# A change to a kernel

A Trainium2 kernel in raw Bass. Each change is traced through the code before it is run; then its result is given, and at the end why.

## The inputs

From the reference program:

~~~python
kernel_name = 'mk_decoder_preln_d1_seqx_r8_1df686'
~~~

The reference program's inputs, by name, type and shape:

~~~text
x: float32 [8, 128, 512]
ctx_4096: float32 [8, 128, 512]
L0_attn_Wq: float32 [512, 512]
L0_attn_Wk: float32 [128, 512]
L0_attn_Wv: float32 [128, 512]
L0_attn_Wo: float32 [512, 512]
L0_xattn_Wq: float32 [512, 4096]
L0_xattn_Wk: float32 [512, 1024]
L0_xattn_Wv: float32 [512, 1024]
L0_xattn_Wo: float32 [4096, 512]
L0_xattn_q_norm_w: float32 [128]
L0_xattn_k_norm_w: float32 [128]
L0_ffn_weight_q4: int32 [8192, 16]
L0_ffn_weight_scale: float32 [8192, 1]
L0_ffn_bias: float32 [512]
~~~

## The kernel

This version passes the check below. Parts that the changes do not touch are left out, as marked.

~~~python
from contextlib import ExitStack
import concourse.bass as bass
from concourse import mybir
ALU = mybir.AluOpType
ACT = mybir.ActivationFunctionType
AX = mybir.AxisListType
F32 = mybir.dt.float32
F32R = mybir.dt.float32r
BF16 = mybir.dt.bfloat16
I32 = mybir.dt.int32
P = 128
B, S, D = 8, 128, 512
C = D // P
H, KVH, HD = 32, 8, 16
G = H // KVH
HALF = HD // 2
XKVH, XG, XD = 8, 4, 128
# ... lines 18 to 21 left out
def wait(eng, sem, count):
    if not (isinstance(count, int) and count <= 0):
        eng.wait_ge(sem, count)
# ... lines 25 to 29 left out
def f32(ap):
    return ap.bitcast(F32)
# ... lines 32 to 41 left out
def self_attention(nc, mem, io):
# ... lines 43 to 46 left out
    with ExitStack() as ctx:
# ... lines 48 to 56 left out
        wo = [sb(f"a_wo_{x}", [P, G, D], F32R) for x in ("hi", "lo")]
        cos = sb("cos", [P, 2, HD])
        sin = sb("sin", [P, 2, HD])
# ... lines 60 to 62 left out
        moments = sb("a_moments", [P, B, 2])
        rstd = sb("a_rstd", [P, B])
        stats2 = sb("a_stats2", [P, 6])
        moments2 = sb("a_moments2", [P, 2])
        rstd2 = sb("a_rstd2", [P, 1])
        xn = sb("a_xn", [P, D])
        xnT = [sb(f"a_xnT_{x}", [P, C, S], F32R) for x in ("hi", "lo")]
        xn2 = sb("a_xn2", [P, D])
        rot_c = sb("rot_c", [P, H + KVH, HD])
        rot_s = sb("rot_s", [P, H + KVH, HD])
        rot = sb("rot", [P, H + KVH, HD])
        q_stack = sb("q_stack", [P, H, 4, HD], F32R)
        k_stack = sb("k_stack", [P, KVH, 2, 2, HD], F32R)
        qT = sb("a_qT", [P, 4, 2, 2, S], F32R)
        kT = [sb(f"a_kT{i}", [P, KVH // 2, 2, S], F32R) for i in range(2)]
        v_pad = [sb(f"a_v_pad{i}", [P, 2 * (P + HD)]) for i in range(2)]
        v_low = [sb(f"a_v_low{i}", [P, 2 * (P + HD)]) for i in range(2)]
        neg_max = sb("a_neg_max", [P, 2, 2 * G])
        total = sb("a_total", [P, H])
        inv = sb("a_inv", [P, H])
        p = sb("a_p", [P, 2, 512])
        pT = sb("a_pT", [P, UNITS, 512])
        inv_wide = sb("a_inv_wide", [P, G, KVH, HD])
        invT = sb("a_invT", [P, G, S])
        o = invT
        oT = [sb(f"a_oT_{x}", [P, G, S], F32R) for x in ("hi", "lo")]
        acc, xT, cT, ident, minus_half = mem["x"], mem["xT"], mem["cT"], mem["ident"], mem["minus_half"]
# ... lines 90 to 96 left out
        (xnT_ps, q_ps, kv_ps, qTu_ps, qTt_ps, kT_ps, s_ps, pT_ps, pv_ps, invT_ps, y_ps, x2T_ps) = signals(
            "xnT_ps q_ps kv_ps qTu_ps qTt_ps kT_ps s_ps pT_ps pv_ps invT_ps y_ps x2T_ps")
        exp_done, xn_hi, q_hi, qT_sb, kT1_sb, invT_sb, o_hi, x2_hi = signals("exp_done xn_hi q_hi qT_sb kT1_sb invT_sb o_hi x2_hi")
        (stats_ok, moments_ok, xn_ok, w_hi, w_lo, wo_hi, wo_lo, xn_lo, max_ok, q_roped, k_roped, v_ok, q_lo) = signals(
            "stats_ok moments_ok xn_ok aw_hi aw_lo awo_hi awo_lo xn_lo max_ok q_roped k_roped v_ok q_lo")
        (pT_sb, kT0_sb, inv_ok, wide_ok, o_ok, o_lo, acc_ok, stats2_ok, moments2_ok, xn2_ok, x2_lo) = signals(
            "pT_sb kT0_sb inv_ok wide_ok o_ok o_lo acc_ok stats2_ok moments2_ok xn2_ok x2_lo")
        (zeroed, consts, var_eps, rstd_ok, var2_eps, rstd2_ok, q_rot, k_rot, k_hi, k_lo, ctx_hi, ctx_lo) = signals(
            "zeroed consts var_eps rstd_ok var2_eps rstd2_ok q_rot k_rot k_hi k_lo ctx_hi ctx_lo")
        wkv_hi, wkv_lo, ident_ok, triangle = signals("awkv_hi awkv_lo ident_ok triangle")
        xw_in, xw_hi, xw_lo, norm_in, scale_ok = signals("xw_in xw_hi xw_lo norm_in scale_ok")
        block = ctx.enter_context(nc.Block())
        def total_columns(k):
            h = k // UNITS_PER_HALF
            if k in LOWER:
                return [G * (4 * c + 2 * r + h) + 2 * m for c in range(2) for m in range(2) for r in range(2)]
            return [G * (4 * (TILE[k] % 2) + 2 * r + h) + 2 * m + 1 for m in range(2) for r in range(2)]
# ... lines 114 to 116 left out
        def _(sp):
            sp.dma_start(acc[:, 0:2, :], io["x"][0:2].rearrange("b s d -> s b d")).then_inc(x0_in, 16)
# ... lines 119 to 123 left out
            sp.dma_start(acc[:, 2:B, :], io["x"][2:B].rearrange("b s d -> s b d")).then_inc(x_in, 16)
# ... lines 125 to 130 left out
                    sp.dma_start(norm_w[:, 0:1], io["q_norm"]).then_inc(norm_in, 16)
                    sp.dma_start(norm_w[:, 1:2], io["k_norm"]).then_inc(norm_in, 16)
                    sp.wait_ge(wo_lo, 1)
                    sp.wait_ge(wkv_lo, 1)
                    sp.dma_start(raw_kv[:].rearrange("p c n -> p (c n)"), io["x_wkv"][0]).then_inc(xw_in, 16)
                    sp.dma_start(raw_qo[:].rearrange("p c n -> p (c n)"), io["x_wq"][0]).then_inc(xw_in, 16)
        @block.gpsimd
        def _(pool):
            pool.memset(minus_half[:], -0.5).then_inc(zeroed, 1)
            pool.memset(ident[:], 0.0).then_inc(zeroed, 1)
            pool.wait_ge(zeroed, 2)
            pool.affine_select(out=ident[:], in_=ident[:], compare_op=ALU.not_equal, fill=1.0, base=0,
                               pattern=[[-1, P]], channel_multiplier=1).then_inc(ident_ok, 1)
            lower, upper = p[:, 0, :], p[:, 1, :]
            pool.memset(p[:], 0.0).then_inc(zeroed, 1)
            pool.wait_ge(zeroed, 3)
            for i, scratch in enumerate((lower, upper)):
                pool.affine_select(out=scratch, in_=scratch, compare_op=ALU.is_ge, fill=NEG, base=-E * i,
                                   pattern=[[0, 8], [-1, E]], channel_multiplier=1).then_inc(triangle, 1)
            pool.wait_ge(triangle, 2)
            pool.affine_select(out=upper, in_=upper, compare_op=ALU.is_ge, fill=0.0, base=-E, pattern=[[0, 8 * E]],
                               channel_multiplier=1).then_inc(triangle, 1)
            pool.wait_ge(triangle, 3)
            pool.tensor_tensor(mask[:].rearrange("p t k -> p (t k)"), lower, upper, ALU.add).then_inc(consts, 1)
            pool.wait_ge(ident_ok, 1)
            pool.tensor_copy(ident16[:], ident[:]).then_inc(consts, 1)
            pool.wait_ge(moments_ok, 1)
            pool.tensor_scalar(rstd[:, 0:2], moments[:, 0:2, 1], LN_EPS, None, ALU.add).then_inc(var_eps, 1)
            pool.wait_ge(var_eps, 1)
            pool.tensor_tensor(rstd[:, 0:2], rstd[:, 0:2], minus_half[:, 0:2], ALU.pow).then_inc(rstd_ok, 1)
            pool.wait_ge(wkv_hi, 1)
            pool.tensor_tensor(wkv[1][:], raw_kv[:], f32(wkv[0][:]), ALU.subtract).then_inc(wkv_lo, 1)
            for t in kT:
                pool.memset(t[:].bitcast(F32), 0.0).then_inc(zeroed, 1)
            for t in v_pad + v_low:
                pool.memset(t[:], 0.0).then_inc(zeroed, 1)
            def rotate_queries(m):
                pool.wait_ge(q_roped, m + 1)
                wait(pool, q_lo, m)
                pool.tensor_tensor(rot[:, 0:H, :], rot_c[:, 0:H, :], rot_s[:, 0:H, :], ALU.add).then_inc(q_rot, 1)
            def rotate_keys(m):
                pool.wait_ge(k_roped, m + 1)
                wait(pool, kT_ps, m)
                pool.tensor_tensor(rot[:, H:, :], rot_c[:, H:, :], rot_s[:, H:, :], ALU.add).then_inc(k_rot, 1)
                c, s, keys = (t[:, H:, :].unsqueeze(2).broadcast_to([P, KVH, 2, HD]) for t in (rot_c, rot_s, rot))
                pool.tensor_tensor(k_stack[:, :, :, 0, :], c, s, ALU.add).then_inc(k_hi, 1)
# ... lines 177 to 187 stand in the diff
                pool.tensor_copy(hi, ctx_raw[:]).then_inc(ctx_hi, 1)
                pool.wait_ge(ctx_hi, n + 1)
                pool.tensor_tensor(lo, ctx_raw[:], f32(hi), ALU.subtract).then_inc(ctx_lo, 1)
            def cross_weights_low(i):
                w, raw = ((wkv, raw_kv), (wq, raw_qo))[i]
                pool.wait_ge(xw_hi, i + 1)
# ... lines 194 to 219 stand in the diff
                act.wait_ge(xnT_ps, m + 1)
                act.activation(xnT[0][:], ps_t[:], ACT.Copy).then_inc(xn_hi, 1)
            def queries_high(m):
                act.wait_ge(q_rot, m + 1)
                wait(act, qTu_ps, 2 * m)
                wait(act, qTt_ps, 2 * m)
                act.activation(q_stack[:, :, 0:2, :], rot[:, 0:H, :].unsqueeze(2).broadcast_to([P, H, 2, HD]),
                               ACT.Copy).then_inc(q_hi, 1)
            def query_tiles(m, i):
                act.wait_ge((qTu_ps, qTt_ps)[i % 2], 2 * m + i // 2 + 1)
                act.activation(qT[:, i], (ps_t if i % 2 else ps_u)[:], ACT.Copy).then_inc(qT_sb, 1)
            def key_tiles(m):
                act.wait_ge(kT_ps, m + 1)
                act.activation(kT[m % 2][E:P, :, 1, :], ps_w[E:P, :].rearrange("p (h s) -> p h s", s=S), ACT.Copy).then_inc(kT1_sb, 1)
            def exps(n, k):
                act.wait_ge(max_ok, UNITS * n + k + 1)
                wait(act, pT_ps, UNITS * n + k - 1)
                if k == 0:
                    wait(act, inv_ok, n)
                width = E if k in LOWER else S
                for t, at in enumerate(total_columns(k)):
                    e = act.activation(p[:, k % 2, t * width:(t + 1) * width], ps_s[k % 2][:, t * width:(t + 1) * width], ACT.Exp,
                                       bias=neg_max[:, k % 2, t:t + 1], accum_out=total[:, at:at + 1])
                e.then_inc(exp_done, 1)
            def inverse_transposed(n):
                act.wait_ge(invT_ps, n + 1)
                wait(act, o_lo, n)
                act.activation(invT[:], ps_u[:], ACT.Copy).then_inc(invT_sb, 1)
            def output_high(n):
                act.wait_ge(o_ok, n + 1)
                act.activation(oT[0][:], o[:], ACT.Copy).then_inc(o_hi, 1)
            def x2_high(n):
                act.wait_ge(x2T_ps, n + 1)
                act.activation(xT[0][:, :, n * S:(n + 1) * S], ps_t[:].rearrange("p (c s) -> p c s", c=C),
                               ACT.Copy).then_inc(x2_hi, 1)
            xn_high(0)
            act.wait_ge(wkv_in, 16)
            act.activation(wkv[0][:], raw_kv[:], ACT.Copy).then_inc(wkv_hi, 1)
            for n in range(-1, B + 1):
                now, after = 0 <= n < B, n + 1 < B
                if after:
                    queries_high(n + 1)
                if now:
                    exps(n, 3)
                if n + 2 < B:
                    xn_high(n + 2)
                if now:
                    exps(n, 4)
                if after:
                    query_tiles(n + 1, 0)
                    key_tiles(n + 1)
                if now:
                    exps(n, 5)
                if after:
# ... lines 274 to 277 left out
                if now:
                    inverse_transposed(n)
                if after:
                    exps(n + 1, 0)
                if now:
                    output_high(n)
                if after:
                    exps(n + 1, 1)
                    query_tiles(n + 1, 3)
                    exps(n + 1, 2)
        @block.vector
        def _(dve):
            def normalised(m):
                dve.wait_ge(rstd_ok, 1 if m < 2 else 2)
                wait(dve, xnT_ps, m)
                dve.tensor_scalar(xn[:], acc[:, m, :], moments[:, m, 0:1], rstd[:, m:m + 1],
                                  ALU.subtract, ALU.mult).then_inc(xn_ok, 1)
            def xn_low(m):
                dve.wait_ge(xn_hi, m + 1)
                dve.tensor_tensor(xnT[1][:], ps_t[:].rearrange("p (c s) -> p c s", c=C), f32(xnT[0][:]),
                                  ALU.subtract).then_inc(xn_lo, 1)
            def rope(source, lo, hi, which, done):
                rows = source.rearrange("p (h d) -> p h d", d=HD)
                def table(t, a, b):
                    return t[:, which, a:b].unsqueeze(1).broadcast_to([P, hi - lo, b - a])
                dve.tensor_tensor(rot_c[:, lo:hi, :], rows, table(cos, 0, HD), ALU.mult)
                dve.tensor_tensor(rot_s[:, lo:hi, 0:HALF], rows[:, :, HALF:], table(sin, 0, HALF), ALU.mult)
                dve.tensor_tensor(rot_s[:, lo:hi, HALF:], rows[:, :, 0:HALF], table(sin, HALF, HD),
                                  ALU.mult).then_inc(done, 1)
            def rope_queries(m):
                dve.wait_ge(q_ps, m + 1)
                wait(dve, q_rot, m)
                rope(ps_u[:], 0, H, 0, q_roped)
            def rope_keys(m):
                dve.wait_ge(kv_ps, m + 1)
                wait(dve, k_hi, m)
                rope(ps_w[:, 0:KVH * HD], H, H + KVH, 1, k_roped)
            def pad_values(m):
                if m < 2:
                    dve.wait_ge(zeroed, 9)
                wait(dve, pv_ps, 2 * m - 2)
                rows = ps_w[:, KVH * HD:2 * KVH * HD].rearrange("p (h c r d) -> p h c r d", h=2, c=2, r=2)
                spread = v_pad[m % 2][:].rearrange("p (h w) -> p h w", h=2)[:, :, 0:P].rearrange("p h (t w) -> p h t w", t=4)
                dve.tensor_copy(spread[:, :, :, 0:HD], rows.rearrange("p h c r d -> p h (c r) d"))
                for r in range(2):
                    spread = v_low[m % 2][E * r:E * r + E].rearrange("p (h w) -> p h w", h=2)[:, :, 0:P].rearrange(
# ... lines 324 to 333 stand in the diff
                dve.tensor_copy(kT[m % 2][0:E, :, 0, :], ps_w[0:E, :].rearrange("p (h s) -> p h s", s=S)).then_inc(kT0_sb, 1)
            def maxima(n, k):
                dve.wait_ge(s_ps, UNITS * n + k + 1)
                blocks = 8 if k in LOWER else 4
                dve.tensor_reduce(neg_max[:, k % 2, 0:blocks], ps_s[k % 2][:].rearrange("p (t s) -> p t s", t=blocks),
                                  AX.X, ALU.max, negate=True).then_inc(max_ok, 1)
            def probs_transposed(n, k):
                dve.wait_ge(pT_ps, UNITS * n + k + 1)
                wait(dve, pv_ps, 2 * n - 1 + k // UNITS_PER_HALF)
# ... lines 343 to 372 stand in the diff
                                  f32(xT[0][:, :, n * S:(n + 1) * S]), ALU.subtract).then_inc(x2_lo, 1)
            def cross_weights_high(i):
                w, raw = ((wkv, raw_kv), (wq, raw_qo))[i]
                dve.wait_ge(xw_in, 32)
                dve.wait_ge((kv_ps, q_ps)[i], B)
                dve.tensor_copy(w[0][:], raw[:]).then_inc(xw_hi, 1)
            def statistics(rows):
                for b in rows:
                    dve.bn_stats(stats[:, b, :], acc[:, b, :]).then_inc(stats_ok, 1)
            dve.wait_ge(x0_in, 16)
            statistics(range(2))
            dve.wait_ge(stats_ok, 2)
            for b in range(2):
                i = dve.bn_aggr(moments[:, b, :], stats[:, b, :])
            i.then_inc(moments_ok, 1)
            normalised(0)
            for c in range(2):
                half = slice(2 * c, 2 * c + 2)
                dve.wait_ge(wq_in[c], 16)
                dve.tensor_copy(wq[0][:, half, :], raw_qo[:, half, :]).then_inc(w_hi, 1)
                if c == 0:
                    xn_low(0)
                dve.wait_ge(w_hi, c + 1)
                dve.tensor_tensor(wq[1][:, half, :], raw_qo[:, half, :], f32(wq[0][:, half, :]), ALU.subtract).then_inc(w_lo, 1)
            normalised(1)
            dve.wait_ge(tab_in, 32)
            for n in range(-1, B + 1):
                now, after, later = 0 <= n < B, n + 1 < B, n + 2 < B
                if after:
                    rope_queries(n + 1)
                if n == -1:
                    rope_keys(0)
                    pad_values(0)
                    dve.wait_ge(x_in, 16)
                    statistics(range(2, B))
                    dve.wait_ge(stats_ok, B)
                    for b in range(2, B):
                        i = dve.bn_aggr(moments[:, b, :], stats[:, b, :])
                    i.then_inc(moments_ok, 1)
                if now:
# ... lines 413 to 426 stand in the diff
                    key_tiles(n + 1)
                if now:
                    maxima(n, 5)
                if later:
                    xn_low(n + 2)
                if n >= 1:
                    statistics_2(n - 1)
# ... lines 434 to 441 stand in the diff
                    cross_weights_high(1)
                if now:
                    inverse_totals(n)
                    probs_transposed(n, 5)
                if later:
                    rope_keys(n + 2)
                if after:
                    maxima(n + 1, 0)
                if n >= 1:
                    x2_low(n - 1)
                if now:
                    output(n)
                if after:
# ... lines 455 to 462 stand in the diff
            dve.scalar_tensor_tensor(mem["key_scale"][:], norm_w[:, 0:1], float(XD) ** -0.5, norm_w[:, 1:2],
                                     ALU.mult, ALU.mult).then_inc(scale_ok, 1)
        @block.tensor
        def _(pe):
            ident_halves = ident[:].rearrange("p (u q) -> p u q", u=2)
            def xn_transposed(m):
                pe.wait_ge(xn_ok, m + 1)
                wait(pe, xn_lo, m)
                wait(pe, qT_sb, 4 * m - 4)
                for c in range(C):
                    mm = pe.transpose(ps_t[:, c * S:(c + 1) * S], xn[:, c * P:(c + 1) * P], ident[:])
                mm.then_inc(xnT_ps, 1)
            def project_queries(m):
                pe.wait_ge(xn_hi, m + 1)
                pe.wait_ge(xn_lo, m + 1)
                wait(pe, qT_sb, 4 * m - 1)
                wait(pe, invT_sb, m - 1)
                split_matmuls(pe, ps_u[:], [(xnT[0][:, c, :], xnT[1][:, c, :], wq[0][:, c, :], wq[1][:, c, :])
                                            for c in range(C)]).then_inc(q_ps, 1)
            def project_keys_values(m):
                pe.wait_ge(xn_hi, m + 1)
                pe.wait_ge(xn_lo, m + 1)
                wait(pe, kT0_sb, m)
                wait(pe, kT1_sb, m)
                split_matmuls(pe, ps_w[:, 0:2 * KVH * HD],
                              [(xnT[0][:, c, :], xnT[1][:, c, :], wkv[0][:, c, :], wkv[1][:, c, :])
                               for c in range(C)]).then_inc(kv_ps, 1)
            def query_tiles(m, i):
                pe.wait_ge(q_lo, m + 1)
                if i == 1:
                    wait(pe, qT_sb, 4 * m)
                    if m + 1 < B:
                        pe.wait_ge(xn_lo, m + 2)
                if i == 2:
                    pe.wait_ge(qT_sb, 4 * m + 1)
                if i == 3:
                    pe.wait_ge(qT_sb, 4 * m + 2)
                    wait(pe, x2_lo, m - 1)
                tile = ps_t if i % 2 else ps_u
                for h in range(4):
                    pair = q_stack[:, 8 * i + 2 * h:8 * i + 2 * h + 2].rearrange("p h a d -> p (h a d)")
                    mm = pe.transpose(halves_apart(tile, h), f32(pair), ident_halves)
                mm.then_inc((qTu_ps, qTt_ps)[i % 2], 1)
            def key_tiles(m):
                pe.wait_ge(k_lo, m + 1)
                pe.wait_ge(v_ok, m + 1)
                wait(pe, acc_ok, m - 1)
# ... lines 510 to 541 left out
            def values(n, h):
# ... lines 543 to 546 left out
                outs = ps_o[:].rearrange("p (g u s) -> p u g s", g=G, u=2)
                def upper_rows():
                    for t in range(4):
                        at = P * h + 32 * t
                        moving = pT[:, UNITS_PER_HALF * h + t // 2, 256 * (t % 2):256 * (t % 2 + 1)]
                        mm = pe.matmul(outs[32 * t:32 * t + 32, 1], v_pad[n % 2][:, at:at + 32],
                                       moving.rearrange("p (g s) -> p g s", g=G), start=False, stop=False, tile_position=(0, 32 * t))
                    return mm
                def lower_rows():
                    for c in range(2):
                        at = P * h + 64 * c
                        moving = pT[:, LOWER[h], 256 * c:256 * (c + 1)]
                        mm = pe.matmul(outs[64 * c:64 * c + 64, 0], v_low[n % 2][:, at:at + 64],
                                       moving.rearrange("p (g s) -> p g s", g=G), start=h == 0, stop=h == 1, tile_position=(0, 64 * c))
# ... lines 561 to 568 left out
            def inverse_transposed(n):
                pe.wait_ge(wide_ok, n + 1)
# ... lines 571 to 573 left out
                for x in range(G):
                    m, u = x // 2, x % 2
                    out = ps_u[:].rearrange("p (m a u q) -> p m u a q", m=2, a=2, u=2)[:, m, u]
                    mm = pe.transpose(out, inv_wide[:, x].rearrange("p j d -> p (j d)"), ident_halves)
                mm.then_inc(invT_ps, 1)
            def project_output(n):
                pe.wait_ge(wo_lo, 1)
                pe.wait_ge(o_lo, n + 1)
# ... lines 582 to 587 left out
                split_matmuls(pe, ps_w[:], [(oT[0][:, g, :], oT[1][:, g, :], wo[0][:, g, :], wo[1][:, g, :])
                                            for g in range(G)]).then_inc(y_ps, 1)
            def xn2_transposed(n):
                pe.wait_ge(xn2_ok, n + 1)
# ... lines 592 to 596 left out
                for c in range(C):
                    mm = pe.transpose(ps_t[:, c * S:(c + 1) * S], xn2[:, c * P:(c + 1) * P], ident[:])
                mm.then_inc(x2T_ps, 1)
# ... lines 600 to 614 left out
            xn_transposed(1)
            pe.wait_ge(consts, 2)
            for n in range(-1, B):
                now, after, later = 0 <= n < B, n + 1 < B, n + 2 < B
                if n >= 1:
                    project_output(n - 1)
                if now:
                    scores(n, 4)
                if later and n >= 0:
                    xn_transposed(n + 2)
                if now:
                    probs_transposed(n, 2)
                if after:
                    key_tiles(n + 1)
                if now:
                    scores(n, 5)
                    probs_transposed(n, 3)
                if after:
                    query_tiles(n + 1, 0)
                if now:
                    values(n, 0)
                if after:
                    query_tiles(n + 1, 2)
                if now:
                    probs_transposed(n, 4)
                if after:
                    query_tiles(n + 1, 1)
                    scores(n + 1, 0)
                if later:
                    project_keys_values(n + 2)
                if now:
                    probs_transposed(n, 5)
                if n >= 1:
                    xn2_transposed(n - 1)
                if after:
                    scores(n + 1, 1)
                if now:
                    inverse_transposed(n)
                    values(n, 1)
                if later:
                    project_queries(n + 2)
                if after:
                    scores(n + 1, 2)
                    query_tiles(n + 1, 3)
                    probs_transposed(n + 1, 0)
                    probs_transposed(n + 1, 1)
                    scores(n + 1, 3)
            pe.wait_ge(exp_done, UNITS * B)
            pe.wait_ge(ctx_lo, B)
            pe.wait_ge(xw_lo, 2)
            for t, src in enumerate((cT, xT)):
                rows = [s[:].rearrange("p (c s) -> p c s", c=C) if s is cT[i] else s for i, s in enumerate(src)]
                mm = split_matmuls(pe, mem["ps_kv"][:, t * 2 * XD:(t + 1) * 2 * XD],
                                   [(rows[0][:, c, 0:S], rows[1][:, c, 0:S], wkv[0][:, c, :], wkv[1][:, c, :])
                                    for c in range(C)])
            mm.then_inc(mem["kv_ps"], 1)
            project_output(B - 1)
            split_matmuls(pe, mem["ps_q"][:], [(xT[0][:, c, 0:S], xT[1][:, c, 0:S], wq[0][:, c, :], wq[1][:, c, :])
                                               for c in range(C)]).then_inc(mem["q_ps"], 1)
            xn2_transposed(B - 1)
def cross_attention_and_linear(nc, mem, io):
    with ExitStack() as ctx:
        def sb(name, shape, dt=F32):
            return ctx.enter_context(nc.sbuf_tensor(name, shape, dt))
        def split(name, shape):
            return [sb(f"{name}_{x}", shape, F32R) for x in ("hi", "lo")]
        def ps(name):
            return ctx.enter_context(nc.psum_tensor(name, [P, 512], F32))
        def signals(names):
            return [ctx.enter_context(nc.semaphore(name)) for name in names.split()]
        NKV, STEPS, R = 2 * XD, XKVH * B, 32
        LAST = XKVH - 1
        raw_wq, raw_wkv, raw_wo = mem["raw_wq"], mem["raw_wkv"], sb("raw_wo", [P, XG, D])
        wq = [mem["wq"], split("wq1", [P, C, D])]
        wkv = [mem["wkv"], split("wkv1", [P, C, NKV])]
        wo = split("wo", [P, XG, D])
        key_scale = mem["key_scale"]
        rms_eps = sb("rms_eps", [P, XG])
        q_squares, k_squares = sb("q_squares", [P, XG, XD], BF16), sb("k_squares", [P, 2, XD], BF16)
        q_mean, k_mean = sb("q_mean", [P, XG]), sb("k_mean", [P, 2])
        q_rms, k_rms = sb("q_rms", [P, 4, XG]), sb("k_rms", [P, 2])
        k_sb = sb("k_sb", [P, 2, XD])
        qk_blocks = sb("qk_blocks", [P, 4, XG + 2, R])
        qk_raw = [sb(f"qk_raw{i}", [P, 4, XG + 2, R]) for i in range(2)]
        qT, kT = split("qT", [P, XG, S]), split("kT", [P, KV])
        v = [split(f"v{i}", [P, 2, XD]) for i in range(5)]
        neg_max, bias = sb("neg_max", [P, XG]), sb("bias", [P, XG])
        total, inv = sb("total", [P, XG]), sb("inv", [P, XG])
        p = sb("p", [P, XG, KV])
        p_blocks = sb("p_blocks", [P, 8, XG, R])
        pT_hi_sb = sb("pT_hi_sb", [P, 4, 2, XG * R], F32R)
        pT_raw = [sb(f"pT_raw{i}", [P, 4, 2, XG * R], F32R) for i in range(2)]
        oT = split("oT", [P, XG, S])
        packed, scale = raw_wq[:, 0:2, :].bitcast(I32), raw_wq[:, 2:4, :]
        xn = raw_wkv[:].rearrange("p c n -> p (c n)").rearrange("p (t o) -> p t o", o=D)
        weights = [xn, raw_wq[:, 0:2, :]]
        bits = [t.bitcast(I32) for t in weights]
        w = wq[0]
        f_bias = sb("f_bias", [P, D])
        stats, moments, rstd = sb("f_stats", [P, B, 6]), sb("f_moments", [P, B, 2]), sb("f_rstd", [P, B])
        xnT = [[wkv[0][x][:, :, i * S:(i + 1) * S] for x in range(2)] for i in range(2)]
        base, y = (raw_wq[:, 2 * i:2 * i + 2, :] for i in range(2))
        acc, xT, cT, ident, minus_half = mem["x"], mem["xT"], mem["cT"], mem["ident"], mem["minus_half"]
        cT = [t[:].rearrange("p (c s) -> p c s", c=C) for t in cT]
        ps_s = [ps(f"ps_s{i}") for i in range(2)]
        ps_q, ps_kv = mem["ps_q"], mem["ps_kv"]
        ps_o, ps_y = ps("ps_o"), ps("ps_y")
# ... lines 722 to 727 left out
        exp_done, k_mean_ok, v_hi, q_mean_ok, pT_hi, qT_hi, kT_hi, o_hi = signals(
            "b_exp_done k_mean_ok v_hi q_mean_ok pT_hi b_qT_hi b_kT_hi b_o_hi")
        max_ok, bias_ok, inv_ok, p_ok, k_ok, v_lo, pT_lo, qT_lo, kT_lo, acc_ok, o_lo = signals(
# ... lines 731 to 738 left out
        stats_ok, moments_ok, xn_ok, xn_lo, out_ok = signals("f_stats_ok f_moments_ok f_xn_ok f_xn_lo f_out_ok")
        xn_hi, var_eps, rstd_ok, base_ok, xnT_ps, f_ps = signals("f_xn_hi f_var_eps f_rstd_ok f_base_ok f_xT_ps f_ps")
# ... lines 741 to 745 left out
        def _(sp):
# ... lines 747 to 772 left out
            def linear_scales(t):
                for g in range(8):
                    sp.dma_start(scale[16 * g:16 * g + 16, t, :],
                                 io["q4_scale"][8 * t + g:8 * t + g + 1, :].broadcast_to([16, D])).then_inc(scale_in, 16)
# ... lines 777 to 784 left out
            for s in range(STEPS):
# ... lines 786 to 801 left out
                if j + 1 == LAST:
                    if b == 5:
                        sp.wait_ge(wq_lo, 2 * LAST)
                        sp.dma_start(packed, io["q4"].rearrange("t p o -> p t o")).then_inc(packed_in, 16)
                        sp.dma_start(f_bias[:], io["bias"].broadcast_to([P, D])).then_inc(bias_in, 16)
# ... lines 807 to 814 left out
        def _(pool):
            def weights_low(w, raw, rows, hi, lo, count):
                pool.wait_ge(hi, count)
                for c in rows:
                    i = pool.tensor_tensor(w[1][:, c, :], raw[:, c, :], f32(w[0][:, c, :]), ALU.subtract)
# ... lines 820 to 829 left out
            def queries_low(s):
                pool.wait_ge(qT_hi, s + 1)
                pool.tensor_tensor(qT[1][:].rearrange("p g (i c) -> p g i c", i=4),
                                   qk_raw[s % 2][:, :, 0:XG, :].rearrange("p i g c -> p g i c"),
                                   f32(qT[0][:]).rearrange("p g (i c) -> p g i c", i=4), ALU.subtract).then_inc(qT_lo, 1)
            def probs_low(s):
                pool.wait_ge(pT_hi, s + 1)
                raw = pT_raw[s % 2][:].rearrange("p i t x -> p (i t x)")
                pool.tensor_tensor(raw, f32(raw), f32(pT_hi_sb[:].rearrange("p i t x -> p (i t x)")),
                                   ALU.subtract).then_inc(pT_lo, 1)
            def linear_weights(b):
                if b in (1, 3):
# ... lines 842 to 844 left out
                    pool.tensor_tensor(weights[h], weights[h], scale, ALU.subtract).then_inc(weights_ok, 1)
                if b in (2, 4):
                    h = b // 2 - 1
                    pool.wait_ge(w_hi, h + 1)
                    pool.tensor_tensor(w[1][:, 2 * h:2 * h + 2, :], weights[h], f32(w[0][:, 2 * h:2 * h + 2, :]),
                                       ALU.subtract).then_inc(w_lo, 1)
            def row_rstd(b):
                pool.wait_ge(moments_ok, b + 1)
                pool.tensor_scalar(rstd[:, b:b + 1], moments[:, b, 1:2], LN_EPS, None, ALU.add).then_inc(var_eps, 1)
                pool.wait_ge(var_eps, b + 1)
                pool.tensor_tensor(rstd[:, b:b + 1], rstd[:, b:b + 1], minus_half[:, 0:1], ALU.pow).then_inc(rstd_ok, 1)
            def row_and_bias(b):
# ... lines 857 to 861 left out
                pool.tensor_tensor(base[:, b % 2, :], acc[:, b, :], f_bias[:], ALU.add).then_inc(base_ok, 1)
# ... lines 863 to 868 left out
            queries_low(0)
            k_rms_step(2)
            q_rms_step(2)
            for s in range(STEPS):
# ... lines 873 to 881 left out
                if s + 1 < STEPS:
                    queries_low(s + 1)
# ... lines 884 to 903 left out
        def _(act):
# ... lines 905 to 937 left out
            def output_high(s):
                act.wait_ge(o_ps, s + 1)
                act.activation(oT[0][:].rearrange("p g (i c) -> p g i c", i=4),
                               ps_o[:].rearrange("p (i g c) -> p g i c", i=4, g=XG), ACT.Copy).then_inc(o_hi, 1)
# ... lines 942 to 944 left out
            def xn_high(b):
                act.wait_ge(xnT_ps, b + 1)
# ... lines 947 to 994 left out
        def _(dve):
            def biases(s):
                dve.wait_ge(q_rms_ok, s + 1)
                for h in range(2):
# ... lines 999 to 1003 left out
                    for g in range(2 * h, 2 * h + 2):
                        i = dve.tensor_scalar(bias[:, g:g + 1], neg_max[:, g:g + 1], q_rms[:, s % 4, g:g + 1], None, ALU.mult)
                    i.then_inc(bias_ok, 1)
            def probs(s, h):
                two = slice(2 * h, 2 * h + 2)
                dve.wait_ge(exp_done, 2 * s + h + 1)
                dve.reciprocal(inv[:, two], total[:, two]).then_inc(inv_ok, 1)
                dve.wait_ge(inv_ok, 2 * s + h + 1)
                dve.tensor_tensor(p[:, two, :], ps_s[h][:].rearrange("p (g k) -> p g k", g=2),
                                  inv[:, two].unsqueeze(2).broadcast_to([P, 2, KV]), ALU.mult).then_inc(p_ok, 1)
# ... lines 1014 to 1016 left out
            def values_low(s):
                dve.wait_ge(v_hi, s + 1)
                dve.tensor_tensor(v[s % 5][1][:], kv_rows[:, :, XD:], f32(v[s % 5][0][:]), ALU.subtract).then_inc(v_lo, 1)
            def keys_blocked(s):
                dve.wait_ge(k_rms_ok, s + 1)
                dve.tensor_tensor(k_sb[:], kv_rows[:, :, 0:XD], k_rms[:].unsqueeze(2).broadcast_to([P, 2, XD]),
                                  ALU.mult).then_inc(k_ok, 1)
# ... lines 1024 to 1032 left out
            def keys_low(s):
                dve.wait_ge(kT_hi, s + 1)
                dve.scalar_tensor_tensor(kT[1][:].rearrange("p (i t c) -> p i t c", i=4, t=2), qk_raw[s % 2][:, :, XG:, :],
                                         key_scale[:, 0:1], f32(kT[0][:]).rearrange("p (i t c) -> p i t c", i=4, t=2),
                                         ALU.mult, ALU.subtract).then_inc(kT_lo, 1)
            def residual(s):
                b = s % B
                dve.wait_ge(y_ps, s + 1)
                dve.tensor_tensor(acc[:, b, :], ps_y[:], acc[:, b, :], ALU.add).then_inc(acc_ok, 1)
            def output_low(s):
                dve.wait_ge(o_hi, s + 1)
                dve.tensor_tensor(oT[1][:].rearrange("p g (i c) -> p g i c", i=4),
                                  ps_o[:].rearrange("p (i g c) -> p g i c", i=4, g=XG),
                                  f32(oT[0][:]).rearrange("p g (i c) -> p g i c", i=4), ALU.subtract).then_inc(o_lo, 1)
            def linear_bits(b):
# ... lines 1048 to 1052 left out
                if b in (1, 3):
# ... lines 1054 to 1056 left out
                    dve.scalar_tensor_tensor(weights[h], bits[h], 2.0 / 15.0, scale, ALU.mult, ALU.mult).then_inc(product_ok, 1)
            def statistics(b):
                dve.wait_ge(acc_ok, LAST * B + b + 1)
                dve.bn_stats(stats[:, b, :], acc[:, b, :]).then_inc(stats_ok, 1)
                dve.wait_ge(stats_ok, b + 1)
                dve.bn_aggr(moments[:, b, :], stats[:, b, :]).then_inc(moments_ok, 1)
            def normalised(b):
                dve.wait_ge(rstd_ok, b + 1)
                if b == 0:
                    dve.wait_ge(w_lo, 1)
                if b >= 2:
                    dve.wait_ge(xnT_ps, b - 1)
                dve.tensor_scalar(xn[:, b % 2, :], acc[:, b, :], moments[:, b, 0:1], rstd[:, b:b + 1], ALU.subtract,
                                  ALU.mult).then_inc(xn_ok, 1)
            def xn_low_row(b):
                dve.wait_ge(xn_hi, b + 1)
                dve.tensor_tensor(xnT[b % 2][1], ps_xn[:].rearrange("p (c s) -> p c s", c=C), f32(xnT[b % 2][0]),
                                  ALU.subtract).then_inc(xn_lo, 1)
# ... lines 1075 to 1088 left out
            for s in range(STEPS):
                j, b = divmod(s, B)
                biases(s)
                if j == LAST:
                    linear_bits(b)
                    if b >= 4:
                        normalised(b - 4)
                probs(s, 0)
                if j == LAST and b >= 5:
                    output_low(s - 2)
                    probs(s, 1)
                else:
                    probs(s, 1)
                    if s >= 2:
                        output_low(s - 2)
# ... lines 1104 to 1118 left out
            normalised(4)
            output_low(STEPS - 2)
            xn_low_row(4)
            normalised(5)
# ... lines 1123 to 1126 left out
            normalised(6)
            out_row(4)
            output_low(STEPS - 1)
# ... lines 1130 to 1132 left out
            normalised(7)
# ... lines 1134 to 1138 left out
        def _(pe):
# ... lines 1140 to 1167 left out
            def values(s):
                pe.wait_ge(pT_lo, s + 1)
                wait(pe, o_lo, s)
# ... lines 1171 to 1173 left out
            def project_output(s):
                j = s // B
                pe.wait_ge(o_lo, s + 1)
                wait(pe, acc_ok, s)
                pe.wait_ge(wo_lo, j + 1)
                split_matmuls(pe, ps_y[:], [(oT[0][:, g, :], oT[1][:, g, :], wo[0][:, g, :], wo[1][:, g, :])
                                            for g in range(XG)]).then_inc(y_ps, 1)
            def xn_transposed(b):
                pe.wait_ge(xn_ok, b + 1)
                wait(pe, xn_lo, b)
                for c in range(C):
                    start = 2 * P * (c % 2) + c // 2
                    mm = pe.transpose(ps_xn[:, c * S:(c + 1) * S], xn[:, b % 2, start:start + 2 * P - 1:2], ident[:])
                mm.then_inc(xnT_ps, 1)
# ... lines 1188 to 1254 left out
def kernel(**inputs):
# ... lines 1256 to 1259 left out
    inv_freq = (1.0 / np.float32(10000.0) ** (np.arange(0, HD, 2, dtype=np.float32) / np.float32(HD))).astype(np.float32)
# ... lines 1261 to 1263 left out
    key_scale = np.float32(1 / np.sqrt(HD))
    laid = {
        "x": a["x"],
        "ctxT": a["ctx_4096"].reshape(B * S, C, P).transpose(1, 2, 0).reshape(C, P, 2, 512).transpose(0, 2, 1, 3).reshape(2 * C, P, 512),
        "a_wq": a["L0_attn_Wq"].T.reshape(C, P, 2, 4, G, HD).transpose(1, 0, 3, 4, 2, 5).reshape(P, C, D),
        "a_wkv": np.concatenate([a[w].T.reshape(C, P, 2, 4, HD).transpose(1, 0, 3, 2, 4).reshape(P, C, KVH * HD)
                                 for w in ("L0_attn_Wk", "L0_attn_Wv")], 2),
        "a_wo": a["L0_attn_Wo"].T.reshape(2, 2, 2, G, HD, D).transpose(2, 0, 1, 4, 3, 5).reshape(P, G, D),
# ... lines 1272 to 1294 left out
~~~

## The check

Each version is built for the chip and then run in the instruction-level simulator with its race detector on. The run must end, and the outputs must be finite and agree with the reference within bounds. A version can fail by a data race, a semaphore race, a deadlock, NaN or inf, wrong values, a read of memory that it has not written, or a refusal by the build. The simulator fills memory that was never written with NaN and refuses most reads of bytes that still belong to an earlier tile.

## Change 1, to the kernel above

~~~diff
--- before.py
+++ after.py
@@ -177,11 +177,32 @@
                 pool.wait_ge(k_rot, m + 1)
                 pool.wait_ge(k_hi, m + 1)
                 pool.tensor_tensor(k_stack[:, :, :, 1, :], keys, f32(k_stack[:, :, :, 0, :]), ALU.subtract).then_inc(k_lo, 1)
-            def rstd_2(n):
+            def queries_low(m):
+                pool.wait_ge(q_hi, m + 1)
+                pool.tensor_tensor(q_stack[:, :, 2:4, :], rot[:, 0:H, :].unsqueeze(2).broadcast_to([P, H, 2, HD]),
+                                   f32(q_stack[:, :, 0:2, :]), ALU.subtract).then_inc(q_lo, 1)
+            def normalised(m):
+                pool.wait_ge(rstd_ok, 2)
+                wait(pool, xnT_ps, m)
+                pool.tensor_scalar(xn[:], acc[:, m, :], moments[:, m, 0:1], rstd[:, m:m + 1],
+                                   ALU.subtract, ALU.mult).then_inc(xn_ok, 1)
+            def normalised_2(n):
                 pool.wait_ge(moments2_ok, n + 1)
                 pool.tensor_scalar(rstd2[:], moments2[:, 1:2], LN_EPS, None, ALU.add).then_inc(var2_eps, 1)
                 pool.wait_ge(var2_eps, n + 1)
                 pool.tensor_tensor(rstd2[:], rstd2[:], minus_half[:, 0:1], ALU.pow).then_inc(rstd2_ok, 1)
+                pool.wait_ge(rstd2_ok, n + 1)
+                wait(pool, x2T_ps, n)
+                pool.tensor_scalar(xn2[:], acc[:, n, :], moments2[:, 0:1], rstd2[:, 0:1],
+                                   ALU.subtract, ALU.mult).then_inc(xn2_ok, 1)
+            def inverse_wide(n):
+                pool.wait_ge(inv_ok, n + 1)
+                wait(pool, invT_ps, n)
+                pool.tensor_copy(inv_wide[:], inv[:].rearrange("p (j x) -> p x j", x=G).unsqueeze(3)
+                                 .broadcast_to([P, G, KVH, HD])).then_inc(wide_ok, 1)
+            def output_low(n):
+                pool.wait_ge(o_hi, n + 1)
+                pool.tensor_tensor(oT[1][:], o[:], f32(oT[0][:]), ALU.subtract).then_inc(o_lo, 1)
             def context(n):
                 pool.wait_ge(ctx_in, 16 * (n + 1))
                 hi, lo = (cT[i][:, n * 512:(n + 1) * 512] for i in range(2))
@@ -194,26 +215,32 @@
                 pool.tensor_tensor(w[1][:], raw[:], f32(w[0][:]), ALU.subtract).then_inc(xw_lo, 1)
             rotate_queries(0)
             rotate_keys(0)
+            queries_low(0)
             pool.wait_ge(moments_ok, 2)
             pool.tensor_scalar(rstd[:, 2:B], moments[:, 2:B, 1], LN_EPS, None, ALU.add).then_inc(var_eps, 1)
             pool.wait_ge(var_eps, 2)
             pool.tensor_tensor(rstd[:, 2:B], rstd[:, 2:B], minus_half[:, 2:B], ALU.pow).then_inc(rstd_ok, 1)
-            for m in range(1, B + 2):
-                if m < B:
-                    rotate_keys(m)
-                if m <= B:
-                    context(m - 1)
-                if m < B:
-                    rotate_queries(m)
-                if m == 1:
+            for n in range(B + 1):
+                if n + 1 < B:
+                    rotate_keys(n + 1)
+                    rotate_queries(n + 1)
+                if n + 2 < B:
+                    normalised(n + 2)
+                if n + 1 < B:
+                    queries_low(n + 1)
+                if n == 0:
                     pool.wait_ge(wo_in, 16)
                     pool.tensor_copy(wo[0][:], raw_qo[:]).then_inc(wo_hi, 1)
                     pool.wait_ge(wo_hi, 1)
                     pool.tensor_tensor(wo[1][:], raw_qo[:], f32(wo[0][:]), ALU.subtract).then_inc(wo_lo, 1)
-                if m >= B:
-                    cross_weights_low(m - B)
-                if m >= 2:
-                    rstd_2(m - 2)
+                if n >= 1:
+                    normalised_2(n - 1)
+                if n < B:
+                    context(n)
+                    inverse_wide(n)
+                    output_low(n)
+                if n >= B - 1:
+                    cross_weights_low(n - B + 1)
         @block.scalar
         def _(act):
             def xn_high(m):
@@ -324,10 +351,6 @@
                         "p h (c r w) -> p h c r w", c=2, r=2)
                     i = dve.tensor_copy(spread[:, :, :, r, 0:HD], rows[0:E, :, :, r, :])
                 i.then_inc(v_ok, 1)
-            def queries_low(m):
-                dve.wait_ge(q_hi, m + 1)
-                dve.tensor_tensor(q_stack[:, :, 2:4, :], rot[:, 0:H, :].unsqueeze(2).broadcast_to([P, H, 2, HD]),
-                                  f32(q_stack[:, :, 0:2, :]), ALU.subtract).then_inc(q_lo, 1)
             def key_tiles(m):
                 dve.wait_ge(kT_ps, m + 1)
                 dve.wait_ge(kT1_sb, m + 1)
@@ -343,30 +366,21 @@
                 dve.tensor_copy(pT[:, k], ps_pT[k % 2][:]).then_inc(pT_sb, 1)
             def inverse_totals(n):
                 dve.wait_ge(exp_done, UNITS * (n + 1))
+                wait(dve, wide_ok, n)
                 dve.reciprocal(inv[:], total[:]).then_inc(inv_ok, 1)
-                dve.wait_ge(inv_ok, n + 1)
-                wait(dve, invT_ps, n)
-                dve.tensor_copy(inv_wide[:], inv[:].rearrange("p (j x) -> p x j", x=G).unsqueeze(3)
-                                .broadcast_to([P, G, KVH, HD])).then_inc(wide_ok, 1)
             def output(n):
                 dve.wait_ge(invT_sb, n + 1)
                 dve.wait_ge(pv_ps, 2 * (n + 1))
                 dve.tensor_tensor(o[:], ps_o[:].rearrange("p (g s) -> p g s", g=G), invT[:], ALU.mult).then_inc(o_ok, 1)
-            def output_low(n):
-                dve.wait_ge(o_hi, n + 1)
-                dve.tensor_tensor(oT[1][:], o[:], f32(oT[0][:]), ALU.subtract).then_inc(o_lo, 1)
             def residual(n):
                 dve.wait_ge(y_ps, n + 1)
                 dve.tensor_tensor(acc[:, n, :], ps_w[:], acc[:, n, :], ALU.add).then_inc(acc_ok, 1)
             def statistics_2(n):
                 dve.wait_ge(acc_ok, n + 1)
+                wait(dve, xn2_ok, n)
                 dve.bn_stats(stats2[:], acc[:, n, :]).then_inc(stats2_ok, 1)
                 dve.wait_ge(stats2_ok, n + 1)
                 dve.bn_aggr(moments2[:], stats2[:]).then_inc(moments2_ok, 1)
-            def normalised_2(n):
-                dve.wait_ge(rstd2_ok, n + 1)
-                dve.tensor_scalar(xn2[:], acc[:, n, :], moments2[:, 0:1], rstd2[:, 0:1],
-                                  ALU.subtract, ALU.mult).then_inc(xn2_ok, 1)
             def x2_low(n):
                 dve.wait_ge(x2_hi, n + 1)
                 dve.tensor_tensor(xT[1][:, :, n * S:(n + 1) * S], ps_t[:].rearrange("p (c s) -> p c s", c=C),
@@ -413,14 +427,10 @@
                     maxima(n, 3)
                     probs_transposed(n, 0)
                     probs_transposed(n, 1)
-                if later and n >= 0:
-                    normalised(n + 2)
                 if n >= 1:
                     residual(n - 1)
                 if now:
                     maxima(n, 4)
-                if after:
-                    queries_low(n + 1)
                 if now:
                     probs_transposed(n, 2)
                 if after:
@@ -434,8 +444,6 @@
                 if now:
                     probs_transposed(n, 3)
                     probs_transposed(n, 4)
-                if n >= 1:
-                    normalised_2(n - 1)
                 if n == B - 2:
                     cross_weights_high(0)
                 if n == B - 1:
@@ -455,8 +463,6 @@
                     maxima(n + 1, 1)
                 if later:
                     pad_values(n + 2)
-                if now:
-                    output_low(n)
                 if after:
                     maxima(n + 1, 2)
             dve.wait_ge(norm_in, 32)
~~~

### Trace

1. Hunks in order.
 - Hunk 1 (Pool helpers): `rstd_2` becomes `normalised_2`, which also writes `xn2` and `xn2_ok`. Pool gains `queries_low` (`q_stack`, `q_lo`), `normalised` (`xn`, `xn_ok`), `inverse_wide` (`inv_wide`, `wide_ok`) and `output_low` (`oT[1]`, `o_lo`).
 - Hunk 2 (Pool order): the loop over m from 1 to B+1 becomes n from 0 to B, with all pieces reordered. The `wo` split, `context` and `cross_weights_low` move relative to the rest.
 - Hunk 3 (DVE): `queries_low` goes.
 - Hunk 4 (DVE): `inverse_totals` loses the wide copy and its waits on `inv_ok` and `invT_ps`, and gains `wait(dve, wide_ok, n)`. `output_low` and `normalised_2` go. `statistics_2` gains `wait(dve, xn2_ok, n)`.
 - Hunks 5 to 7 (DVE order): the calls of the four moved helpers go. `normalised(0)` and `normalised(1)` stay on DVE.

2. Operand legality. The Trainium skill's PSUM page says GpSimd cannot touch PSUM. The new Pool operands are `rot`, `q_stack`, `acc`, `moments`, `rstd`, `xn`, `moments2`, `rstd2`, `xn2`, `inv`, `inv_wide`, `o` (which is `invT`) and `oT`. All are printed as `sb(...)` buffers or come from `mem` and were already read that way by DVE; `acc` is also a DMA target, so it is in SBUF. No PSUM operand moved.

3. Is `q_stack` overwritten early? For m = 1, Pool waits for `q_hi` 2. ACT's `queries_high(1)` waited for `qTu_ps` 2 and `qTt_ps` 2, so all four tiles of m = 0 were read. The query columns of `rot` are rewritten only after `wait(pool, q_lo, m)`, and `q_lo` m follows `q_hi` m. Both readers are covered.

4. Does `xn_ok`, now raised by two engines, admit an ambiguous wait? DVE raises it to 1 and 2. Pool's `normalised(2)` first meets `wait(pool, xnT_ps, m)` with m = 2, and PE's second transpose follows `xn_ok` 2. The third increment is therefore ordered after the first two, and the same wait protects `xn`. The input row `acc[:, 2]` arrives before `moments_ok` 2, which Pool waited for, because DVE passed `x_in` 16 first.

5. `moments2` and `rstd2`: `statistics_2(1)` waits for `xn2_ok` 1, so Pool has finished reading row 0's moments. Pool rewrites `rstd2` for n = 1 only after `moments2_ok` 2, which follows that same `xn2_ok` 1. `xn2` is held by `wait(pool, x2T_ps, n)`.

6. `inv` and `inv_wide`: for n = 1 DVE waits for `wide_ok` 1 before `reciprocal`, and Pool waits for `inv_ok` 2 and `invT_ps` 1. Both directions have a wait.

7. `oT[1]`: DVE used to run `residual(n - 1)` before `output_low(n)`, so it had seen `y_ps` n. Does Pool still follow it? Pool waits for `o_hi` n+1, ACT for `o_ok` n+1, and DVE's `output(n)` is issued after `residual(n - 1)` waited for `y_ps` n. The chain holds. `invT` itself is rewritten by ACT only after `wait(act, o_lo, n)`.

8. First trips for blocking. Pool calls `queries_low(0)` (`q_hi` 1, which ACT gives from `q_rot` 1), then waits for `moments_ok` 2, which DVE gives in trip -1. At n = 0, `rotate_keys(1)` needs `k_roped` 2 and `kT_ps` 1, `rotate_queries(1)` needs `q_roped` 2, and `normalised(2)` needs `xnT_ps` 2. PE supplies all their sources in trip -1 or earlier. `output_low(0)` then waits for `o_hi` 1. None of these needs a later Pool call. The SP lines that issue `wo_in` and most of the `ctx_in` loads are left out, so the swap of the `wo` split and `context(0)` is not judged.

9. Middle trip n = 3. PE starts with `project_output(2)`, needing `o_lo` 3 from Pool trip 2. PE's `xn_transposed(5)` needs `xn_ok` 6 from Pool trip 3, after `rotate_queries(4)`, whose `q_roped` 5 rests on PE's `project_queries(4)` of trip 2. `normalised_2(2)` needs `moments2_ok` 3, from DVE's `statistics_2(2)` after `residual(2)`, whose `y_ps` 3 came at the start of PE's trip. PE needs `xn2_ok` 3 only later. Progress is possible.

10. Last trips, B = 8. At n = 7 Pool runs `normalised_2(6)`, `context(7)`, `inverse_wide(7)`, `output_low(7)` and then `cross_weights_low(0)`, so `xw_lo` becomes 1 once `xw_hi` 1 arrives. At n = 8 the order is `if n >= 1: normalised_2(n - 1)`, then `if n >= B - 1: cross_weights_low(n - B + 1)`. So `normalised_2(7)` precedes `cross_weights_low(1)`.

11. What does `normalised_2(7)` need? `pool.wait_ge(moments2_ok, n + 1)` is 8. DVE raises that in `statistics_2(7)`, in its trip n = 8, after `dve.wait_ge(acc_ok, n + 1)`, also 8. `acc_ok` 8 comes from `residual(7)`, which waits for `y_ps` 8.

12. Who gives `y_ps` 8? PE's loop is `range(-1, B)` and calls `project_output(n - 1)` up to 6, giving `y_ps` 7. `project_output(B - 1)` stands after the loop, behind `pe.wait_ge(xw_lo, 2)`. The second `xw_lo` increment is in `cross_weights_low(1)`, queued on Pool behind `normalised_2(7)`.

13. This closes a cycle: PE waits for `xw_lo` 2, Pool for `moments2_ok` 8, DVE for `y_ps` 8, which only PE can give. The removed order ran `cross_weights_low(m - B)` before `rstd_2(m - 2)`. At m = 9 the second weight split came first, and PE was released. No increment elsewhere in the printed lines breaks the cycle, and it does not depend on timing.

14. Weighing: the moved buffers keep their orderings through steps 3 to 7, so no earlier race is found. The final-trip cycle is met on every schedule. The forecast is that Pool, DVE and PE will stop there and the run will not end.

Verdict before the run: it deadlocks (chance of passing: 3 in 100).

### Result

The version deadlocked.

~~~text
DeadlockException: Deadlock detected!
simulate(): machine quiescent with 44 timeline(s) still parked — deadlock:
  core 0 I-1444: parked on SemWait { wait: SyncWait { sync_type: semaphore, id: 120, ant_name: Some("y_ps"), wait_mode: sem_ge_imm, wait_value: Some(8), wait_reg: None }, receive_overhead_ns: 7 }
  core 0 I-3037: parked on SemWait { wait: SyncWait { sync_type: semaphore, id: 172, ant_name: Some("xw_lo"), wait_mode: sem_ge_imm, wait_value: Some(2), wait_reg: None }, receive_overhead_ns: 29 }
~~~

## Trying a fix

Steps 10 to 13 found it: `y_ps` 8 is the wait of DVE's `residual(7)`, `xw_lo` 2 is PE's after its loop. Pool's `moments2_ok` 8 is among parked waits not shown. The repair must put `cross_weights_low(1)` before `normalised_2(7)`.

~~~diff
--- before.py
+++ after.py
@@ -234,4 +234,6 @@
                     pool.wait_ge(wo_hi, 1)
                     pool.tensor_tensor(wo[1][:], raw_qo[:], f32(wo[0][:]), ALU.subtract).then_inc(wo_lo, 1)
+                if n >= B - 1:
+                    cross_weights_low(n - B + 1)
                 if n >= 1:
                     normalised_2(n - 1)
@@ -240,6 +242,4 @@
                     inverse_wide(n)
                     output_low(n)
-                if n >= B - 1:
-                    cross_weights_low(n - B + 1)
         @block.scalar
         def _(act):
~~~

At n = 8 Pool now needs only `xw_hi` 2, from DVE's trip 7, so `xw_lo` 2 frees PE for `y_ps` 8. At n = 7 the split needs `xw_hi` 1, from trip 6, so moving it ahead of `normalised_2(6)` adds no cycle. Its wait still follows the last projection reads of the weights. The remaining risk is a race in the tail or in left-out lines that the stop hid; it seems small. Chance of passing: 88 in 100.

The patched version passed the check.

The run confirms that the reordered Pool queue lets all engines finish within the check's bounds; the patched version was not run on a chip. It cures the fault and keeps every moved helper on Pool. `cross_weights_low(0)` also moves ahead of `normalised_2(6)`, which the cycle did not require. The try's "must put" is too strong: by the code, PE could wait for `xw_lo` 1 there and for 2 after `project_output(B - 1)`, untested.

## Why change 1 failed

The deciding rule comes from the code and the Trainium skill's architecture page. Each engine runs its own instruction stream and syncs through semaphores, so a parked wait holds what follows it on that engine. Before the change `cross_weights_low(m - B)` stood ahead of `rstd_2(m - 2)`, and row 7's `normalised_2` was on DVE. A chip would hang too, as each increment these waits need is queued behind another of them, on any timing.

The trace in hindsight. Steps 10 to 13 decided it, and they hold. Step 8 left the `wo_in` and `ctx_in` loads open because SP lines are missing; the patched version keeps the `wo` split ahead of `context(0)` and passed. Steps 3 to 7 on the moved buffers fit that run too, as the patched version keeps those moves.

To carry over. When work is moved onto an engine's queue ahead of an increment another engine waits for, follow that queue's last trips: check that no earlier wait there needs something the waiting engine issues only after its wait.
